# A change to a kernel

A Trainium2 kernel in raw Bass. Each change is traced through the code before it is run; then its result is given, and at the end why.

## The inputs

From the reference program:

~~~python
kernel_name = 'mk_sandwich_d1_jaxref_r8_c92947'
_drawn_inputs = setup_inputs
def setup_inputs(seed: int=0):
    np.random.seed(seed)
    _w = jnp.asarray
    def _L0_attn_setup():
        import jax, jax.numpy as jnp
        import numpy as np
        import math
        B, T, D = (4, 512, 256)
        H = 16
        HD = D // H
        L = 64
        K_TOP = 4
        key = jax.random.key(seed)
        ks = jax.random.split(key, 10)
        lim = 1.0 / math.sqrt(D)
        u = lambda k, shape: jax.random.uniform(k, shape, jnp.float32, -lim, lim)
        return {'hidden_states': jax.random.normal(ks[0], (B, T, D), jnp.float32), 'Wq': u(ks[1], (D, D)), 'bq': u(ks[2], (D,)), 'Wk': u(ks[3], (D, D)), 'bk': u(ks[4], (D,)), 'Wv': u(ks[5], (D, D)), 'bv': u(ks[6], (D,)), 'Wo': u(ks[7], (D, D)), 'bo': u(ks[8], (D,)), 'latent_keys': jax.random.normal(ks[9], (L, D), jnp.float32) * 0.1}
    _L0_attn_in = _L0_attn_setup()
    def _L0_ffn_setup():
        import jax, jax.numpy as jnp
        import numpy as np
        HIDDEN = 256
        INTER = 688
        LUT_SIZE = 16
        def _ghost_linear(x, idx, lut):
            w = lut[idx]
            return jnp.einsum('bsh,oh->bso', x, w)
        key = jax.random.key(seed)
        k_x, k_lut, k_g, k_u, k_d = jax.random.split(key, 5)
        x = jax.random.normal(k_x, (2, 512, HIDDEN), dtype=jnp.float32)
        lut = jax.random.normal(k_lut, (LUT_SIZE,), dtype=jnp.float32) * 0.02
        gate_idx = jax.random.randint(k_g, (INTER, HIDDEN), 0, LUT_SIZE, dtype=jnp.int32)
        up_idx = jax.random.randint(k_u, (INTER, HIDDEN), 0, LUT_SIZE, dtype=jnp.int32)
        down_idx = jax.random.randint(k_d, (HIDDEN, INTER), 0, LUT_SIZE, dtype=jnp.int32)
        return {'x': x, 'lut': lut, 'gate_idx': gate_idx, 'up_idx': up_idx, 'down_idx': down_idx}
    _L0_ffn_in = _L0_ffn_setup()
    _d = {'L0_attn_hidden_states': _L0_attn_in['hidden_states'], 'L0_attn_Wq': _L0_attn_in['Wq'], 'L0_attn_bq': _L0_attn_in['bq'], 'L0_attn_Wk': _L0_attn_in['Wk'], 'L0_attn_bk': _L0_attn_in['bk'], 'L0_attn_Wv': _L0_attn_in['Wv'], 'L0_attn_bv': _L0_attn_in['bv'], 'L0_attn_Wo': _L0_attn_in['Wo'], 'L0_attn_bo': _L0_attn_in['bo'], 'L0_attn_latent_keys': _L0_attn_in['latent_keys'], 'L0_ffn_lut': _L0_ffn_in['lut'], 'L0_ffn_gate_idx': _L0_ffn_in['gate_idx'], 'L0_ffn_up_idx': _L0_ffn_in['up_idx'], 'L0_ffn_down_idx': _L0_ffn_in['down_idx']}
    _x0 = _d['L0_attn_hidden_states']
    _d['L0_attn_hidden_states'] = jax.random.normal(jax.random.fold_in(jax.random.key(seed), 1), (1, 2048, 256), dtype=_x0.dtype)
    del _x0
    return _d
def setup_inputs(seed=0):
    import zlib
    import numpy as np
    out = dict(_drawn_inputs(seed))
    spreads = {}
    factors = {'L0_attn_bq': 2.692}
    for name, (base, spread) in spreads.items():
        noise = np.random.default_rng([zlib.crc32(name.encode()), seed]).standard_normal(out[name].shape)
        drawn = base * np.exp(spread * noise) if base else spread * noise
        out[name] = jnp.asarray(drawn.astype(out[name].dtype))
    for name, factor in factors.items():
        out[name] = (out[name] * factor).astype(out[name].dtype)
    return out
~~~

## The kernel

This version passes the check below. Parts that the changes do not touch are left out, as marked.

~~~python
from contextlib import ExitStack
import concourse.bass as bass
from concourse import mybir
F32 = mybir.dt.float32
F32R = mybir.dt.float32r
I32 = mybir.dt.int32
ALU = mybir.AluOpType
ACT = mybir.ActivationFunctionType
AX_X = mybir.AxisListType.X
P = 128
T = 2048
D = 256
H = 16
# ... lines 14 to 17 left out
LUT = 16
EPS = 1e-5
KC = D // P
NT = 2
G = T // (NT * P)
GT = NT * P
HC = H // KC
J = H * L // P
LROW = L + K_TOP
FC = INTER // P
TAIL = INTER - FC * P
TU = 64
NC = FC + 1
GUW = FC * 2 * P + P
WALL = KC * GUW + NC * D
SENTINEL = 3.0e38
MARK = -3.0e38
PIECES = [(i * GUW // 4, GUW // 4) for i in range(4 * KC)] + [(KC * GUW + i * NC * D // 4, NC * D // 4) for i in range(4)]
PW = max(w for _, w in PIECES)
def build(nc, x_d, wq_d, bq_d, wv_d, bv_d, wo_d, bo_d, lat_d, latT_d, lut_d, gi_d, ui_d, di_d, out_d):
    ctx = ExitStack()
    with ctx:
        def sb(name, shape, dt=F32):
            return ctx.enter_context(nc.sbuf_tensor(name, shape, dt))
        def sem(name):
            return ctx.enter_context(nc.semaphore(name))
        x = sb("x", [P, G * NT, D])
        ident = sb("ident", [P, P])
# ... lines 46 to 52 left out
        whi = sb("whi", [P, 3, KC, D], F32R)
        wlo = sb("wlo", [P, 3, KC, D], F32R)
# ... lines 55 to 59 left out
        dn, y = late[:, 0:NT, :], late[:, NT:2 * NT, :]
        lb32 = late[:, :, :].rearrange("p (c t) d -> p c (t d)", c=KC)
        lbhi = sb("lbhi", [P, KC, HC * L], F32R)
        lblo = sb("lblo", [P, KC, HC * L], F32R)
        lw = sb("lw", [P, J, 2 * HD])
        lut = sb("lut", [P, LUT])
        dlut = sb("dlut", [P, LUT // 2])
        idx = sb("idx", [P, WALL], I32)
        bits = sb("bits", [P, 4, PW], I32)
        cand = sb("cand", [P, LUT // 2, PW])
        fhi = sb("fhi", [P, WALL], F32R)
        flo = sb("flo", [P, WALL], F32R)
# ... lines 72 to 78 left out
        xn = sb("xn", [P, NT, D])
        xThi = sb("xThi", [P, KC, GT], F32R)
        xTlo = sb("xTlo", [P, KC, GT], F32R)
        qhi = sb("qhi", [P, KC, GT], F32R)
        qlo = sb("qlo", [P, KC, GT], F32R)
        lg = [sb(f"lg{t}", [P, H, LROW]) for t in range(NT)]
        rep = [sb(f"rep{t}", [P, H, LROW]) for t in range(NT)]
        m8 = [sb(f"m8_{t}", [P, H, 8]) for t in range(NT)]
        e4 = [sb(f"e4_{t}", [P, H, K_TOP]) for t in range(NT)]
        w4 = [sb(f"w4_{t}", [P, H, K_TOP]) for t in range(NT)]
        s4 = [sb(f"s4_{t}", [P, H]) for t in range(NT)]
        r4 = [sb(f"r4_{t}", [P, H]) for t in range(NT)]
        pr = [sb(f"pr{t}", [P, H, L]) for t in range(NT)]
        mk = [sb(f"mk{t}", [P, H, L]) for t in range(NT)]
# ... lines 93 to 99 stand in the diff
        th = sb("th", [P, 2, GT])
        ga = sb("ga", [P, 2, GT])
        h32 = sb("h32", [P, 2, GT])
        hhi = sb("hhi", [P, NC, GT], F32R)
        hlo = sb("hlo", [P, NC, GT], F32R)
        LP = [ctx.enter_context(nc.psum_tensor(f"LP{t}", [P, H * L], F32)) for t in range(NT)]
        GU = [ctx.enter_context(nc.psum_tensor(f"GU{i}", [P, 2, GT], F32)) for i in range(2)]
        X = ctx.enter_context(nc.psum_tensor("X", [P, KC, GT], F32))
        Y = ctx.enter_context(nc.psum_tensor("Y", [P, NT, D], F32))
# ... lines 109 to 112 left out
        s_i = sem("indices_loaded")
# ... lines 114 to 117 left out
        s_dl = sem("lut_steps_made")
        s_bit = sem("index_bits_made")
        s_cand = sem("lut_candidates_made")
        s_sel = sem("lut_selected")
        s_sel_step = sem("lut_level_selected")
        s_fhi = sem("ffn_weights_hi_made")
        s_flo = sem("ffn_weights_lo_made")
# ... lines 125 to 130 left out
        s_xn = sem("xn_made")
        s_xT = sem("xT_in_psum")
        s_xThi = sem("xT_hi")
        s_xTlo = sem("xT_lo")
# ... lines 135 to 142 left out
        s_w4 = sem("top_exps")
        s_s4 = sem("top_sums")
        s_r4 = sem("top_reciprocals")
        s_sh = sem("logits_shifted")
        s_ex = sem("exps")
        s_mk = sem("masks")
        s_pr = sem("probs")
        s_pT = sem("pT_in_psum")
# ... lines 151 to 155 left out
        s_an = sem("attn_out_normed")
        s_x2 = sem("residual_made")
        s_rn = sem("residual_normed")
        s_rT = sem("rT_in_psum")
        s_rThi = sem("rT_hi")
        s_rTlo = sem("rT_lo")
# ... lines 162 to 165 left out
        s_hhi = sem("h_hi")
        s_hlo = sem("h_lo")
        s_dn = sem("down_in_psum")
        s_dnn = sem("down_normed")
        s_y = sem("out_made")
        s_out = sem("out_stored")
        N_LB = HC + 2
# ... lines 173 to 178 stand in the diff
            xg = x_d.rearrange("(g t p) d -> g p t d", p=P, t=NT)
            sp.dma_start(x[:, 0:NT, :], xg[0]).then_inc(s_x0, 16)
            sp.dma_start(w32[:, 0, :, :], wq_d.rearrange("(c p) n -> p c n", p=P)).then_inc(s_w, 16)
# ... lines 182 to 184 left out
            for h in range(HC):
                sp.dma_start(lb32[h * HD:(h + 1) * HD, :, h * L:(h + 1) * L],
                             latT_d.rearrange("(c h d) l -> h d c l", c=KC, h=HC)[h]).then_inc(s_lb, 16)
# ... lines 188 to 193 left out
            for g in range(1, G):
                sp.dma_start(x[:, g * NT:(g + 1) * NT, :], xg[g]).then_inc(s_xr, 16)
            def store(g):
                sp.wait_ge(s_y, g + 1)
                sp.dma_start(out_d[bass.ds(g * GT, GT), :].rearrange("(t p) d -> p t d", p=P), y[:, :, :])\
                  .then_inc(s_out, 16)
            with sp.Fori(0, G) as g:
                store(g)
            sp.wait_ge(s_out, 16 * (G + 1))
        @block.tensor
        def _(pe):
            def split3(out, lhs, rhs, first, last, skip=False):
                (lh, ll), (rh, rl) = lhs, rhs
# ... lines 207 to 218 stand in the diff
                    for c in range(KC):
                        last = split3(GU[0][:, m, :],
# ... lines 221 to 226 stand in the diff
                    for c in range(KC):
                        last = split3(LP[t][:, c * HC * L:(c + 1) * HC * L],
# ... lines 229 to 254 stand in the diff
                    for c in range(KC):
# ... lines 256 to 267 stand in the diff
                for f in range(NC):
                    if f >= 2:
                        pe.wait_ge(s_h, NC * g + f - 1)
                    if f < FC:
                        for u in range(2):
                            for c in range(KC):
                                at = c * GUW + (2 * f + u) * P
                                last = split3(GU[f % 2][:, u, :], [w[:, at:at + P] for w in (fhi, flo)],
                                              [w[:, c, :] for w in (rThi, rTlo)], c == 0, c == KC - 1)
                    else:
                        for c in range(KC):
                            at = c * GUW + 2 * FC * P
# ... lines 280 to 286 stand in the diff
                    pe.wait_ge(s_hlo, NC * g + f + 1)
                    at = KC * GUW + f * D
                    for t in range(NT):
                        last = split3(Y[:, t, :], [w[0:rows, f, t * P:(t + 1) * P] for w in (hhi, hlo)],
# ... lines 291 to 316 stand in the diff
            act.wait_ge(s_pad, 3)
            for c in range(KC):
                at = c * GUW
                pair = idx[:, at:at + 2 * FC * P].rearrange("p (f u n) -> p f u n", u=2, n=P)
                for u, src in ((0, gi_d), (1, ui_d)):
                    rows = src[c * P:(c + 1) * P, :]
                    act.dma_start(pair[:, :, u, :], rows[:, 0:FC * P].rearrange("p (f n) -> p f n", n=P))\
                       .then_inc(s_i, 16)
                    act.dma_start(idx[:, at + 2 * FC * P + u * TU:at + 2 * FC * P + u * TU + TAIL],
                                  rows[:, FC * P:INTER]).then_inc(s_i, 16)
            at = KC * GUW
# ... lines 328 to 346 stand in the diff
                    last = act.activation(qhi[:, m, :], GU[0][:, m, :], ACT.Identity, bias=bqv[:, 0, m:m + 1])
# ... lines 348 to 355 stand in the diff
                act.wait_ge(s_sh, NT * g + t + 1)
                act.activation(pr[t][:, :, :], pr[t][:, :, :], ACT.Exp, scale=HD ** -0.5).then_inc(s_ex, 1)
            def top_exps(g, t):
                act.wait_ge(s_e4, NT * g + t + 1)
                act.activation(w4[t][:, :, :], e4[t][:, :, :], ACT.Exp, scale=HD ** -0.5).then_inc(s_w4, 1)
            def probs_turned(g, t):
                act.wait_ge(s_pT, NT * g + t + 1)
                act.activation(pT[:, :, t * P:(t + 1) * P], LP[t][:, :].rearrange("p (j n) -> p j n", n=P), ACT.Copy)\
                   .then_inc(s_pTs, 1)
            def attn(g):
                act.wait_ge(s_a, g + 1)
                for m in range(KC):
# ... lines 368 to 379 stand in the diff
                act.activation(th[0:rows, f % 2, :], GU[f % 2][0:rows, 0, :], ACT.Tanh, scale=0.5).then_inc(s_th, 1)
            def h_hi(g, f):
                rows = P if f < FC else TAIL
# ... lines 383 to 392 stand in the diff
            for i in range(3):
# ... lines 394 to 454 stand in the diff
                dve.memset(spare[:, :], 0.0)
            def stats(k, src, g):
                for t in range(NT):
                    last = dve.bn_stats(st[k][:, t, :], src(t))
                last.then_inc(s_st[k], 1)
                dve.wait_ge(s_st[k], g + 1)
                held()
                for t in range(NT):
# ... lines 463 to 476 stand in the diff
            def low(dst, src, hi, done):
# ... lines 478 to 484 stand in the diff
                dve.wait_ge(s_qhi, g + 1)
                for m in range(KC):
                    last = biased_low(qlo[:, m, :], GU[0][:, m, :], bqv[:, 0, m:m + 1], qhi[:, m, :])
                last.then_inc(s_qlo, 1)
            def attn(g):
                dve.wait_ge(s_ahi, g + 1)
                for m in range(KC):
                    last = biased_low(alo[:, m, :], X[:, m, :], bqv[:, 1, m:m + 1], ahi[:, m, :])
# ... lines 493 to 503 stand in the diff
                if b == H:
                    last.then_inc(s_top, 1)
            def mark(g, t, a=0, b=H):
                for h in range(a, b):
                    last = dve.match_replace(rep[t][:, h, :], m8[t][:, h, :], lg[t][:, h, :], MARK)
                if b == H:
                    last.then_inc(s_rep, 1)
            def shift_top(g, t):
                dve.wait_ge(s_top, NT * g + t + 1)
                dve.tensor_tensor(e4[t][:, :, :], m8[t][:, :, K_TOP:2 * K_TOP],
                                  m8[t][:, :, K_TOP:K_TOP + 1].broadcast_to([P, H, K_TOP]), ALU.subtract)\
                   .then_inc(s_e4, 1)
            def masks(g, t):
                dve.wait_ge(s_w4, NT * g + t + 1)
                dve.tensor_reduce(s4[t][:, :], w4[t][:, :, :], AX_X, ALU.add).then_inc(s_s4, 1)
                dve.wait_ge(s_s4, NT * g + t + 1)
# ... lines 520 to 526 stand in the diff
            def gate(g, f):
                rows, at, u = (P, 0, 1) if f < FC else (TAIL, TU, 0)
                dve.wait_ge(s_th, NC * g + f + 1)
                dve.scalar_tensor_tensor(ga[0:rows, f % 2, :], th[0:rows, f % 2, :], 1.0, GU[f % 2][0:rows, 0, :],
                                         ALU.add, ALU.mult).then_inc(s_ga, 1)
                dve.wait_ge(s_ga, NC * g + f + 1)
                if f >= 2:
                    dve.wait_ge(s_hhi, NC * g + f - 1)
                    dve.wait_ge(s_hlo, NC * g + f - 1)
                dve.tensor_tensor(h32[0:rows, f % 2, :], ga[0:rows, f % 2, :],
                                  GU[f % 2][at:at + rows, u, :], ALU.mult).then_inc(s_h, 1)
            dve.wait_ge(s_x0, 16)
            stats_x(0)
            dve.wait_ge(s_whi, 1)
            low(lblo[:, :, :], lb32[:, :, :], lbhi[:, :, :], s_wlo)
            for i in range(3):
                dve.wait_ge(s_whi, i + 2)
# ... lines 544 to 630 stand in the diff
            pool.memset(lw[:, :, :], 0.0).then_inc(s_pad, 1)
            for c in range(KC):
                pool.memset(idx[:, c * GUW + 2 * FC * P:(c + 1) * GUW], 0)
            pool.memset(idx[:, KC * GUW + FC * D:WALL], 0).then_inc(s_pad, 2)
# ... lines 635 to 640 left out
            pool.memset(ident[:, :], 0.0).then_inc(s_cst, 1)
            pool.wait_ge(s_cst, 1)
            pool.affine_select(out=ident[:, :], in_=ident[:, :], compare_op=ALU.not_equal, fill=1.0,
                               base=0, pattern=[[-1, P]], channel_multiplier=1).then_inc(s_cst, 1)
            pool.wait_ge(s_cst, 2)
            def rstds(k, g):
                pool.wait_ge(s_mv[k], g + 1)
                pool.tensor_tensor(ve[k][:, :], mv[k][:, :, 1], eps[:, :], ALU.add).then_inc(s_ve[k], 1)
                pool.wait_ge(s_ve[k], g + 1)
                pool.tensor_tensor(rstd[k][:, :], ve[k][:, :], half[:, :], ALU.pow).then_inc(s_rs[k], 1)
                pool.wait_ge(s_rs[k], g + 1)
# ... lines 652 to 664 stand in the diff
            def probs(g, t):
                pool.wait_ge(s_ex, NT * g + t + 1)
                pool.wait_ge(s_mk, NT * g + t + 1)
                pool.tensor_tensor(pr[t][:, :, :], pr[t][:, :, :], mk[t][:, :, :], ALU.mult).then_inc(s_pr, 1)
            def h_lo(g, f):
                rows = P if f < FC else TAIL
                pool.wait_ge(s_hhi, NC * g + f + 1)
                pool.tensor_tensor(hlo[0:rows, f, :], h32[0:rows, f % 2, :], hhi[0:rows, f, :].bitcast(F32),
                                   ALU.subtract).then_inc(s_hlo, 1)
# ... lines 674 to 711 stand in the diff
    from concourse.bass_utils import run_bass_kernel_spmd
    def a(name):
# ... lines 714 to 727 left out
    out = nc.dram_tensor("out", (T, D), F32, kind="ExternalOutput").ap()
    build(nc, *args, out)
    r = run_bass_kernel_spmd(nc, [arrays], core_ids=[0])
    return r.results[0]["out"].reshape(1, T, D)
~~~

## The check

Each version is built for the chip and then run in the instruction-level simulator with its race detector on. The run must end, and the outputs must be finite and agree with the reference within bounds. A version can fail by a data race, a semaphore race, a deadlock, NaN or inf, wrong values, a read of memory that it has not written, or a refusal by the build. The simulator fills memory that was never written with NaN and refuses most reads of bytes that still belong to an earlier tile.

## Change 1, to the kernel above

~~~diff
--- before.py
+++ after.py
@@ -93,7 +93,6 @@
         ahi = sb("ahi", [P, KC, GT], F32R)
         alo = sb("alo", [P, KC, GT], F32R)
         an = sb("an", [P, NT, D])
-        x2 = sb("x2", [P, NT, D])
         rn = sb("rn", [P, NT, D])
         rThi = sb("rThi", [P, KC, GT], F32R)
         rTlo = sb("rTlo", [P, KC, GT], F32R)
@@ -173,6 +172,10 @@
         def after(eng, s, value):
             if not isinstance(value, int) or value > 0:
                 eng.wait_ge(s, value)
+        def tile_of(buffer, g, t):
+            if isinstance(g, int):
+                return buffer[:, NT * g + t, :]
+            return buffer[:, bass.ds(NT * g + t, 1), :].rearrange("p a d -> p (a d)")
         block = ctx.enter_context(nc.Block())
         @block.sync
         def _(sp):
@@ -207,12 +210,18 @@
                 pe.matmul(out, lh, rh, start=first, stop=False, skip_group_check=skip)
                 pe.matmul(out, lh, rl, start=False, stop=False, skip_group_check=skip)
                 return pe.matmul(out, ll, rh, start=False, stop=last, skip_group_check=skip)
-            def front(g):
-                pe.wait_ge(s_xn, g + 1)
+            def turn(src, done):
                 for t in range(NT):
                     for c in range(KC):
-                        last = pe.transpose(X[:, c, t * P:(t + 1) * P], xn[:, t, c * P:(c + 1) * P], ident[:, :])
-                last.then_inc(s_xT, 1)
+                        last = pe.transpose(GU[1][:, c, t * P:(t + 1) * P], src[:, t, c * P:(c + 1) * P], ident[:, :])
+                last.then_inc(done, 1)
+            def turn_x(g):
+                pe.wait_ge(s_xn, g + 1)
+                turn(xn, s_xT)
+            def turn_residual(g):
+                pe.wait_ge(s_rn, g + 1)
+                turn(rn, s_rT)
+            def q(g):
                 pe.wait_ge(s_xThi, g + 1)
                 pe.wait_ge(s_xTlo, g + 1)
                 for m in range(KC):
@@ -221,6 +230,12 @@
                                       [w[:, 0, c, m * P:(m + 1) * P] for w in (whi, wlo)],
                                       [w[:, c, :] for w in (xThi, xTlo)], c == 0, c == KC - 1)
                 last.then_inc(s_q, 1)
+            def v(g):
+                for m in range(KC):
+                    for c in range(KC):
+                        split3(X[:, m, :], [w[:, 1, c, m * P:(m + 1) * P] for w in (whi, wlo)],
+                               [w[:, c, :] for w in (xThi, xTlo)], m == 0 and c == 0, False, skip=True)
+            def logits(g):
                 pe.wait_ge(s_qhi, g + 1)
                 pe.wait_ge(s_qlo, g + 1)
                 for t in range(NT):
@@ -229,26 +244,24 @@
                                       [w[:, c, t * P:(t + 1) * P] for w in (qhi, qlo)],
                                       [w[:, c, :] for w in (lbhi, lblo)], True, True)
                     last.then_inc(s_l, 1)
-            def attend(g):
-                for m in range(KC):
-                    for c in range(KC):
-                        split3(X[:, m, :], [w[:, 1, c, m * P:(m + 1) * P] for w in (whi, wlo)],
-                               [w[:, c, :] for w in (xThi, xTlo)], m == 0 and c == 0, False, skip=True)
+            def turn_probs(g):
                 for t in range(NT):
                     pe.wait_ge(s_pr, NT * g + t + 1)
                     for j in range(J):
                         last = pe.transpose(LP[t][:, j * P:(j + 1) * P],
                                             pr[t][:, 2 * j:2 * j + 2, :].rearrange("p h l -> p (h l)"), ident[:, :])
                     last.then_inc(s_pT, 1)
+            def weigh(g):
                 pe.wait_ge(s_pTs, NT * g + NT)
                 for j in range(J):
                     r, m = 32 * (j % 4), j // 4
                     last = pe.matmul(X[r:r + 2 * HD, m, :], lw[:, j, :], pT[:, j, :], start=False,
                                      stop=True, skip_group_check=True)
                 last.then_inc(s_a, 1)
+            def attn_out(g):
                 pe.wait_ge(s_ahi, g + 1)
                 pe.wait_ge(s_alo, g + 1)
-                after(pe, s_dnn, g)
+                after(pe, s_dnn, g - 1)
                 for t in range(NT):
                     pe.matmul(Y[:, t, :], ones[:, :], bohi[:, :], start=True, stop=False)
                     pe.matmul(Y[:, t, :], ones[:, :], bolo[:, :], start=False, stop=False)
@@ -256,12 +269,6 @@
                         last = split3(Y[:, t, :], [w[:, c, t * P:(t + 1) * P] for w in (ahi, alo)],
                                       [w[:, 2, c, :] for w in (whi, wlo)], False, c == KC - 1)
                 last.then_inc(s_o, 1)
-            def turn_residual(g):
-                pe.wait_ge(s_rn, g + 1)
-                for t in range(NT):
-                    for c in range(KC):
-                        last = pe.transpose(X[:, c, t * P:(t + 1) * P], rn[:, t, c * P:(c + 1) * P], ident[:, :])
-                last.then_inc(s_rT, 1)
             def gate_up(g):
                 pe.wait_ge(s_rThi, g + 1)
                 pe.wait_ge(s_rTlo, g + 1)
@@ -280,7 +287,9 @@
                             last = split3(GU[f % 2][:, 0, :], [w[:, at:at + P] for w in (fhi, flo)],
                                           [w[:, c, :] for w in (rThi, rTlo)], c == 0, c == KC - 1)
                     last.then_inc(s_gu, 1)
-            def down(g):
+            def down(g, after_attn):
+                if after_attn:
+                    pe.wait_ge(s_an, g + 2)
                 for f in range(NC):
                     rows = P if f < FC else TAIL
                     pe.wait_ge(s_hhi, NC * g + f + 1)
@@ -291,26 +300,39 @@
                                       [w[0:rows, at:at + D] for w in (fhi, flo)], f == 0 and t == 0, f == NC - 1,
                                       skip=True)
                 last.then_inc(s_dn, 1)
-            def body(g):
-                front(g + 1)
-                turn_residual(g)
-                gate_up(g)
-                down(g)
-                attend(g + 1)
+            def body(g, ffn=True, attn=True, front=True):
+                if attn:
+                    turn_probs(g + 1)
+                if front:
+                    turn_x(g + 2)
+                if attn:
+                    weigh(g + 1)
+                if front:
+                    q(g + 2)
+                if attn:
+                    attn_out(g + 1)
+                if front:
+                    logits(g + 2)
+                if ffn:
+                    turn_residual(g)
+                if front:
+                    v(g + 2)
+                if ffn:
+                    gate_up(g)
+                    down(g, attn)
             pe.wait_ge(s_cst, 2)
             pe.wait_ge(s_whi, 5)
             pe.wait_ge(s_wlo, 5)
             pe.wait_ge(s_lb, 16 * N_LB)
-            front(0)
-            attend(0)
+            body(-2, ffn=False, attn=False)
+            body(-1, ffn=False)
             pe.wait_ge(s_fhi, len(PIECES))
             pe.wait_ge(s_flo, len(PIECES))
-            with pe.Fori(0, G - 2) as g:
+            body(0)
+            with pe.Fori(1, G - 2) as g:
                 body(g)
-            body(G - 2)
-            turn_residual(G - 1)
-            gate_up(G - 1)
-            down(G - 1)
+            body(G - 2, front=False)
+            body(G - 1, attn=False, front=False)
         @block.scalar
         def _(act):
             act.dma_start(lut[:, :], lut_d.rearrange("(a n) -> a n", a=1).broadcast_to([P, LUT])).then_inc(s_i, 16)
@@ -328,19 +350,17 @@
             act.dma_start(idx[:, at:at + FC * D].rearrange("p (f n) -> p f n", n=D),
                           di_d[0:FC * P, :].rearrange("(f p) n -> p f n", p=P)).then_inc(s_i, 16)
             act.dma_start(idx[0:TAIL, at + FC * D:at + NC * D], di_d[FC * P:INTER, :]).then_inc(s_i, 16)
-            def apply(k, dst, src, g, done, tiles):
+            def apply(k, dst, src, g, done):
                 act.wait_ge(s_nb[k], g + 1)
                 for t in range(NT):
                     last = act.activation(dst[:, t, :], src(t), ACT.Identity, bias=nb[k][:, t:t + 1],
                                           scale=rstd[k][:, t:t + 1])
                 last.then_inc(done, 1)
             def norm_x(g):
-                after(act, s_xT, g)
-                apply("x", xn, lambda t: x[:, NT * g + t, :] if isinstance(g, int)
-                      else x[:, bass.ds(NT * g + t, 1), :].rearrange("p a d -> p (a d)"), g, s_xn, None)
+                apply("x", xn, lambda t: tile_of(x, g, t), g, s_xn)
             def xT(g):
                 act.wait_ge(s_xT, g + 1)
-                act.activation(xThi[:, :, :], X[:, :, :], ACT.Copy).then_inc(s_xThi, 1)
+                act.activation(xThi[:, :, :], GU[1][:, :, :], ACT.Copy).then_inc(s_xThi, 1)
             def q(g):
                 act.wait_ge(s_q, g + 1)
                 for m in range(KC):
@@ -348,8 +368,6 @@
                 last.then_inc(s_qhi, 1)
             def logits(g, t):
                 act.wait_ge(s_l, NT * g + t + 1)
-                after(act, s_mk, NT * (g - 1) + t + 1)
-                after(act, s_sh, NT * (g - 1) + t + 1)
                 act.activation(lg[t][:, :, 0:L], LP[t][:, :].rearrange("p (h l) -> p h l", l=L), ACT.Copy)\
                    .then_inc(s_lg, 1)
             def exps(g, t):
@@ -368,12 +386,12 @@
                     last = act.activation(ahi[:, m, :], X[:, m, :], ACT.Identity, bias=bqv[:, 1, m:m + 1])
                 last.then_inc(s_ahi, 1)
             def norm_attn(g):
-                apply("a", an, lambda t: Y[:, t, :], g, s_an, None)
+                apply("a", an, lambda t: Y[:, t, :], g, s_an)
             def norm_residual(g):
-                apply("r", rn, lambda t: x2[:, t, :], g, s_rn, None)
+                apply("r", rn, lambda t: tile_of(x, g, t), g, s_rn)
             def rT(g):
                 act.wait_ge(s_rT, g + 1)
-                act.activation(rThi[:, :, :], X[:, :, :], ACT.Copy).then_inc(s_rThi, 1)
+                act.activation(rThi[:, :, :], GU[1][:, :, :], ACT.Copy).then_inc(s_rThi, 1)
             def tanh(g, f):
                 rows = P if f < FC else TAIL
                 act.wait_ge(s_gu, NC * g + f + 1)
@@ -383,10 +401,7 @@
                 act.wait_ge(s_h, NC * g + f + 1)
                 act.activation(hhi[0:rows, f, :], h32[0:rows, f % 2, :], ACT.Copy).then_inc(s_hhi, 1)
             def norm_down(g):
-                apply("d", dn, lambda t: Y[:, t, :], g, s_dnn, None)
-            def front_part(g):
-                xT(g)
-                q(g)
+                apply("d", dn, lambda t: Y[:, t, :], g, s_dnn)
             act.wait_ge(s_w, 16 * 6)
             act.wait_ge(s_lb, 16 * N_LB)
             act.activation(lbhi[:, :, :], lb32[:, :, :], ACT.Copy).then_inc(s_whi, 1)
@@ -394,61 +409,71 @@
                 act.activation(whi[:, i, :, :], w32[:, i, :, :], ACT.Copy).then_inc(s_whi, 1)
             act.activation(bohi[:, :], bo32[:, :], ACT.Copy).then_inc(s_whi, 1)
             norm_x(0)
-            xT(0)
-            q(0)
-            logits(0, 0)
-            logits(0, 1)
-            exps(0, 0)
-            top_exps(0, 0)
-            exps(0, 1)
-            top_exps(0, 1)
-            norm_x(1)
-            probs_turned(0, 0)
-            probs_turned(0, 1)
-            attn(0)
-            for i, (a, w) in enumerate(PIECES):
-                act.wait_ge(s_bit, i + 1)
-                for j in range(LUT // 2):
-                    last = act.activation(cand[:, j, 0:w], bits[:, 0, 0:w], ACT.Identity,
-                                          bias=lut[:, 2 * j:2 * j + 1], scale=dlut[:, j:j + 1])
-                last.then_inc(s_cand, 1)
-                act.wait_ge(s_sel, i + 1)
-                act.activation(fhi[:, a:a + w], cand[:, 0, 0:w], ACT.Copy, scale=1.0 if a < KC * GUW else 0.5)\
-                   .then_inc(s_fhi, 1)
-            def body(g, front=True, ahead=True):
-                if front:
-                    xT(g + 1)
-                norm_attn(g)
-                if front:
-                    q(g + 1)
-                    logits(g + 1, 0)
-                norm_residual(g)
-                if front:
-                    logits(g + 1, 1)
-                rT(g)
-                if front:
-                    top_exps(g + 1, 0)
-                    exps(g + 1, 0)
-                tanh(g, 0)
-                for f in range(1, NC):
-                    tanh(g, f)
-                    h_hi(g, f - 1)
-                    if front and f == 3:
-                        top_exps(g + 1, 1)
-                        exps(g + 1, 1)
-                h_hi(g, NC - 1)
-                if ahead:
-                    norm_x(g + 2)
-                if front:
+            def ffn_weights(pieces):
+                for i in pieces:
+                    a, w = PIECES[i]
+                    act.wait_ge(s_bit, i + 1)
+                    for j in range(LUT // 2):
+                        last = act.activation(cand[:, j, 0:w], bits[:, 0, 0:w], ACT.Identity,
+                                              bias=lut[:, 2 * j:2 * j + 1], scale=dlut[:, j:j + 1])
+                    last.then_inc(s_cand, 1)
+                    act.wait_ge(s_sel, i + 1)
+                    act.activation(fhi[:, a:a + w], cand[:, 0, 0:w], ACT.Copy, scale=1.0 if a < KC * GUW else 0.5)\
+                       .then_inc(s_fhi, 1)
+            def body(g, ffn=True, attn_=True, front=True, ahead=True):
+                if attn_:
                     probs_turned(g + 1, 0)
                     probs_turned(g + 1, 1)
-                norm_down(g)
-                if front:
+                if front:
+                    xT(g + 2)
+                if attn_:
                     attn(g + 1)
-            with act.Fori(0, G - 2) as g:
+                if front:
+                    q(g + 2)
+                if ffn and not front:
+                    rT(g)
+                if attn_:
+                    norm_attn(g + 1)
+                if front:
+                    logits(g + 2, 0)
+                    logits(g + 2, 1)
+                if ffn and front:
+                    rT(g)
+                if front and not ffn:
+                    top_exps(g + 2, 0)
+                    exps(g + 2, 0)
+                    top_exps(g + 2, 1)
+                    exps(g + 2, 1)
+                if ffn:
+                    tanh(g, 0)
+                    for f in range(1, NC):
+                        tanh(g, f)
+                        h_hi(g, f - 1)
+                        if front and f == 1:
+                            top_exps(g + 2, 0)
+                            exps(g + 2, 0)
+                        if attn_ and f == 3:
+                            norm_residual(g + 1)
+                    h_hi(g, NC - 1)
+                elif attn_:
+                    norm_residual(g + 1)
+                if front and ffn:
+                    top_exps(g + 2, 1)
+                    exps(g + 2, 1)
+                if ahead:
+                    norm_x(g + 3)
+                if ffn:
+                    norm_down(g)
+            body(-2, ffn=False, attn_=False)
+            ffn_weights(range(0, len(PIECES) // 2))
+            body(-1, ffn=False)
+            ffn_weights(range(len(PIECES) // 2, len(PIECES)))
+            body(0)
+            with act.Fori(1, G - 3) as g:
                 body(g)
-            body(G - 2, ahead=False)
-            body(G - 1, front=False, ahead=False)
+            body(G - 3, ahead=False)
+            body(G - 2, front=False, ahead=False)
+            body(G - 1, attn_=False, front=False, ahead=False)
         @block.vector
         def _(dve):
             def held():
@@ -463,14 +488,13 @@
                     last = dve.bn_aggr(mv[k][:, t, :], st[k][:, t, :])
                 last.then_inc(s_mv[k], 1)
             def stats_x(g):
-                stats("x", lambda t: x[:, NT * g + t, :] if isinstance(g, int)
-                      else x[:, bass.ds(NT * g + t, 1), :].rearrange("p a d -> p (a d)"), g)
+                stats("x", lambda t: tile_of(x, g, t), g)
             def stats_attn(g):
                 dve.wait_ge(s_o, g + 1)
                 stats("a", lambda t: Y[:, t, :], g)
             def stats_residual(g):
                 dve.wait_ge(s_x2, g + 1)
-                stats("r", lambda t: x2[:, t, :], g)
+                stats("r", lambda t: tile_of(x, g, t), g)
             def stats_down(g):
                 dve.wait_ge(s_dn, g + 1)
                 stats("d", lambda t: Y[:, t, :], g)
@@ -478,7 +502,7 @@
                 return dve.tensor_tensor(dst, src, hi.bitcast(F32), ALU.subtract).then_inc(done, 1)
             def xT(g):
                 dve.wait_ge(s_xThi, g + 1)
-                low(xTlo[:, :, :], X[:, :, :], xThi[:, :, :], s_xTlo)
+                low(xTlo[:, :, :], GU[1][:, :, :], xThi[:, :, :], s_xTlo)
             def biased_low(dst, src, bias, hi):
                 return dve.scalar_tensor_tensor(dst, src, bias, hi.bitcast(F32), ALU.add, ALU.subtract)
             def q(g):
@@ -493,11 +517,10 @@
                 last.then_inc(s_alo, 1)
             def rT(g):
                 dve.wait_ge(s_rThi, g + 1)
-                low(rTlo[:, :, :], X[:, :, :], rThi[:, :, :], s_rTlo)
+                low(rTlo[:, :, :], GU[1][:, :, :], rThi[:, :, :], s_rTlo)
             def top(g, t, a=0, b=H):
                 if a == 0:
                     dve.wait_ge(s_lg, NT * g + t + 1)
-                    after(dve, s_sh, NT * (g - 1) + t + 1)
                     held()
                 for h in range(a, b):
                     last = dve.max(m8[t][:, h, :], lg[t][:, h, :])
@@ -520,7 +543,6 @@
                 dve.reciprocal(r4[t][:, :], s4[t][:, :]).then_inc(s_r4, 1)
                 dve.wait_ge(s_r4, NT * g + t + 1)
                 dve.wait_ge(s_rep, NT * g + t + 1)
-                after(dve, s_pr, NT * (g - 1) + t + 1)
                 dve.scalar_tensor_tensor(mk[t][:, :, :], rep[t][:, :, 0:L], MARK,
                                          r4[t][:, :].rearrange("p (h a) -> p h a", a=1).broadcast_to([P, H, L]),
                                          ALU.is_equal, ALU.mult).then_inc(s_mk, 1)
@@ -544,87 +566,96 @@
                 low(wlo[:, i, :, :], w32[:, i, :, :], whi[:, i, :, :], s_wlo)
             dve.wait_ge(s_whi, 5)
             low(bolo[:, :], bo32[:, :], bohi[:, :], s_wlo)
-            xT(0)
-            q(0)
-            top(0, 0)
-            shift_top(0, 0)
-            mark(0, 0)
-            masks(0, 0)
-            top(0, 1)
-            shift_top(0, 1)
-            mark(0, 1)
-            masks(0, 1)
+            pairs = lut[:, :].rearrange("p (j e) -> p j e", e=2)
+            def ffn_weights(pieces):
+                if pieces[0] == 0:
+                    dve.wait_ge(s_i, 16 * (3 + 4 * KC))
+                    dve.tensor_tensor(dlut[:, :], pairs[:, :, 1], pairs[:, :, 0], ALU.subtract).then_inc(s_dl, 1)
+                    dve.wait_ge(s_dl, 1)
+                for i in pieces:
+                    a, w = PIECES[i]
+                    if i:
+                        dve.wait_ge(s_fhi, i)
+                    for b in range(4):
+                        last = dve.tensor_scalar(bits[:, b, 0:w], idx[:, a:a + w], 1 << b, None, ALU.bitwise_and)
+                    last.then_inc(s_bit, 1)
+                    dve.wait_ge(s_bit, i + 1)
+                    dve.wait_ge(s_cand, i + 1)
+                    for b in range(1, 4):
+                        step = 1 << (b - 1)
+                        for j in range(0, LUT // 2, 2 * step):
+                            last = dve.copy_predicated(cand[:, j, 0:w], bits[:, b, 0:w], cand[:, j + step, 0:w])
+                        if b < 3:
+                            last.then_inc(s_sel_step, 1)
+                            dve.wait_ge(s_sel_step, 2 * i + b)
+                    last.then_inc(s_sel, 1)
+                    dve.wait_ge(s_sel, i + 1)
+                    dve.wait_ge(s_fhi, i + 1)
+                    dve.scalar_tensor_tensor(flo[:, a:a + w], cand[:, 0, 0:w], 1.0 if a < KC * GUW else 0.5,
+                                             fhi[:, a:a + w].bitcast(F32), ALU.mult, ALU.subtract).then_inc(s_flo, 1)
+                    dve.wait_ge(s_flo, i + 1)
+            def body(g, ffn=True, attn_=True, front=True, ahead=True):
+                if front:
+                    xT(g + 2)
+                if attn_:
+                    attn(g + 1)
+                if front:
+                    q(g + 2)
+                if ffn and not front:
+                    rT(g)
+                if attn_:
+                    stats_attn(g + 1)
+                if front:
+                    top(g + 2, 0)
+                    shift_top(g + 2, 0)
+                if ffn and front:
+                    rT(g)
+                if front:
+                    mark(g + 2, 0)
+                if attn_ and front:
+                    stats_residual(g + 1)
+                if front:
+                    masks(g + 2, 0)
+                if ffn:
+                    gate(g, 0)
+                if front:
+                    top(g + 2, 1, 0, HC)
+                if ffn:
+                    gate(g, 1)
+                if attn_ and not front:
+                    stats_residual(g + 1)
+                if front:
+                    top(g + 2, 1, HC, H)
+                    shift_top(g + 2, 1)
+                if ffn:
+                    gate(g, 2)
+                if front:
+                    mark(g + 2, 1, 0, HC)
+                if ffn:
+                    gate(g, 3)
+                if front:
+                    mark(g + 2, 1, HC, H)
+                if ffn:
+                    gate(g, 4)
+                if front:
+                    masks(g + 2, 1)
+                if ffn:
+                    gate(g, 5)
+                if ahead:
+                    stats_x(g + 3)
+                if ffn:
+                    stats_down(g)
             dve.wait_ge(s_xr, 16 * (G - 1))
-            stats_x(1)
-            attn(0)
-            dve.wait_ge(s_i, 16 * (3 + 4 * KC))
-            pairs = lut[:, :].rearrange("p (j e) -> p j e", e=2)
-            dve.tensor_tensor(dlut[:, :], pairs[:, :, 1], pairs[:, :, 0], ALU.subtract).then_inc(s_dl, 1)
-            n_sel = 0
-            for i, (a, w) in enumerate(PIECES):
-                if i:
-                    dve.wait_ge(s_fhi, i)
-                dve.wait_ge(s_sel, i) if i else None
-                for b in range(4):
-                    last = dve.tensor_scalar(bits[:, b, 0:w], idx[:, a:a + w], 1 << b, None, ALU.bitwise_and)
-                if i == 0:
-                    dve.wait_ge(s_dl, 1)
-                last.then_inc(s_bit, 1)
-                dve.wait_ge(s_bit, i + 1)
-                dve.wait_ge(s_cand, i + 1)
-                for b in range(1, 4):
-                    step = 1 << (b - 1)
-                    for j in range(0, LUT // 2, 2 * step):
-                        last = dve.copy_predicated(cand[:, j, 0:w], bits[:, b, 0:w], cand[:, j + step, 0:w])
-                        n_sel += 1
-                    if b < 3:
-                        last.then_inc(s_sel_step, 1)
-                        dve.wait_ge(s_sel_step, 2 * i + b)
-                last.then_inc(s_sel, 1)
-                dve.wait_ge(s_sel, i + 1)
-                dve.wait_ge(s_fhi, i + 1)
-                dve.scalar_tensor_tensor(flo[:, a:a + w], cand[:, 0, 0:w], 1.0 if a < KC * GUW else 0.5,
-                                         fhi[:, a:a + w].bitcast(F32), ALU.mult, ALU.subtract).then_inc(s_flo, 1)
-                dve.wait_ge(s_flo, i + 1)
-            def body(g, front=True, ahead=True):
-                if front:
-                    xT(g + 1)
-                stats_attn(g)
-                if front:
-                    q(g + 1)
-                    top(g + 1, 0)
-                    shift_top(g + 1, 0)
-                stats_residual(g)
-                if front:
-                    mark(g + 1, 0)
-                rT(g)
-                if front:
-                    masks(g + 1, 0)
-                    top(g + 1, 1, 0, HC)
-                gate(g, 0)
-                if front:
-                    top(g + 1, 1, HC, H)
-                    shift_top(g + 1, 1)
-                gate(g, 1)
-                if front:
-                    mark(g + 1, 1, 0, HC)
-                gate(g, 2)
-                if front:
-                    mark(g + 1, 1, HC, H)
-                gate(g, 3)
-                if front:
-                    masks(g + 1, 1)
-                gate(g, 4)
-                gate(g, 5)
-                if ahead:
-                    stats_x(g + 2)
-                stats_down(g)
-                if front:
-                    attn(g + 1)
-            with dve.Fori(0, G - 2) as g:
+            body(-2, ffn=False, attn_=False)
+            ffn_weights(range(0, len(PIECES) // 2))
+            body(-1, ffn=False)
+            ffn_weights(range(len(PIECES) // 2, len(PIECES)))
+            body(0)
+            with dve.Fori(1, G - 3) as g:
                 body(g)
-            body(G - 2, ahead=False)
-            body(G - 1, front=False, ahead=False)
+            body(G - 3, ahead=False)
+            body(G - 2, front=False, ahead=False)
+            body(G - 1, attn_=False, front=False, ahead=False)
         @block.gpsimd
         def _(pool):
             pool.memset(lb32[:, :, :], 0.0)
@@ -652,13 +683,13 @@
                 pool.tensor_tensor(mr[k][:, :], mv[k][:, :, 0], rstd[k][:, :], ALU.mult).then_inc(s_mr[k], 1)
                 pool.wait_ge(s_mr[k], g + 1)
                 pool.tensor_tensor(nb[k][:, :], mr[k][:, :], minus[:, :], ALU.mult).then_inc(s_nb[k], 1)
+            def rows_of(g):
+                return x[:, NT * g:NT * g + NT, :] if isinstance(g, int) else x[:, bass.ds(NT * g, NT), :]
             def residual(g):
                 pool.wait_ge(s_an, g + 1)
-                src = x[:, NT * g:NT * g + NT, :] if isinstance(g, int) else x[:, bass.ds(NT * g, NT), :]
-                pool.tensor_tensor(x2[:, :, :], an[:, :, :], src, ALU.add).then_inc(s_x2, 1)
+                pool.tensor_tensor(rows_of(g), an[:, :, :], rows_of(g), ALU.add).then_inc(s_x2, 1)
             def shift(g, t):
                 pool.wait_ge(s_top, NT * g + t + 1)
-                after(pool, s_pT, NT * (g - 1) + t + 1)
                 pool.tensor_tensor(pr[t][:, :, :], lg[t][:, :, 0:L],
                                    m8[t][:, :, K_TOP:K_TOP + 1].broadcast_to([P, H, L]), ALU.subtract)\
                     .then_inc(s_sh, 1)
@@ -674,38 +705,41 @@
             def output(g):
                 pool.wait_ge(s_dnn, g + 1)
                 pool.wait_ge(s_out, 16 * (g + 1))
-                pool.tensor_tensor(y[:, :, :], dn[:, :, :], x2[:, :, :], ALU.add).then_inc(s_y, 1)
+                pool.tensor_tensor(y[:, :, :], dn[:, :, :], rows_of(g), ALU.add).then_inc(s_y, 1)
+            def body(g, ffn=True, attn=True, front=True, ahead=True):
+                if attn:
+                    rstds("a", g + 1)
+                    residual(g + 1)
+                if front:
+                    shift(g + 2, 0)
+                if attn:
+                    rstds("r", g + 1)
+                if front:
+                    probs(g + 2, 0)
+                if ffn:
+                    h_lo(g, 0)
+                    h_lo(g, 1)
+                if front:
+                    shift(g + 2, 1)
+                if ffn:
+                    for f in range(2, NC):
+                        h_lo(g, f)
+                if front:
+                    probs(g + 2, 1)
+                if ahead:
+                    rstds("x", g + 3)
+                if ffn:
+                    rstds("d", g)
+                    output(g)
             rstds("x", 0)
-            shift(0, 0)
-            probs(0, 0)
-            shift(0, 1)
-            probs(0, 1)
-            rstds("x", 1)
-            def body(g, front=True, ahead=True):
-                rstds("a", g)
-                residual(g)
-                rstds("r", g)
-                if front:
-                    shift(g + 1, 0)
-                    probs(g + 1, 0)
-                h_lo(g, 0)
-                h_lo(g, 1)
-                if front:
-                    shift(g + 1, 1)
-                h_lo(g, 2)
-                h_lo(g, 3)
-                if front:
-                    probs(g + 1, 1)
-                h_lo(g, 4)
-                h_lo(g, 5)
-                if ahead:
-                    rstds("x", g + 2)
-                rstds("d", g)
-                output(g)
-            with pool.Fori(0, G - 2) as g:
+            body(-2, ffn=False, attn=False)
+            body(-1, ffn=False)
+            body(0)
+            with pool.Fori(1, G - 3) as g:
                 body(g)
-            body(G - 2, ahead=False)
-            body(G - 1, front=False, ahead=False)
+            body(G - 3, ahead=False)
+            body(G - 2, front=False, ahead=False)
+            body(G - 1, attn=False, front=False, ahead=False)
 def kernel(**inputs):
     import numpy as np
     import concourse.bacc as bacc
~~~

### Trace

1. The diff, hunk by hunk.
 - SBUF: `x2` is removed. `tile_of` is added and slices a buffer by int or by register.
 - PE: `front`/`attend` are split into `turn_x`, `q`, `v`, `logits`, `turn_probs`, `weigh` and `attn_out`. The transposes of xn and rn move from bank X to bank GU[1]. `attn_out` now waits for `s_dnn` at g-1, and `down` waits for `s_an` at g+2. The body spans ffn(g), attn(g+1) and front(g+2).
 - ACT: the waits on `s_xT` in `norm_x` and on `s_mk` and `s_sh` in `logits` go. xT and rT read GU[1]. `ffn_weights` runs in two halves. The body has a new order.
 - DVE: the waits on `s_sh` in `top` and on `s_pr` in `masks` go. The weights are halved here too, and the body has a new order.
 - Pool: the residual is added in place into x. The `s_pT` wait in `shift` goes. The body has a new order.

2. Constants: G = 8, INTER = 688, so FC = 5, TAIL = 48, NC = 6, and there are 12 pieces. PSUM holds LP0 (2 banks), LP1 (2), GU0, GU1, X and Y, 8 banks in all. SBUF shrinks.

3. GU[1] is now shared. Can `turn_x(g+2)` overwrite the f=5 gate output of g-1? `down(g-1)` on PE waited for `s_hhi` and `s_hlo` at f=5, which follow `s_h`, hence gate(5) and its tanh. `turn_residual(g)` comes after `q(g+2)`, which waited for `s_xThi` and `s_xTlo`. `gate_up` f=1 comes after `s_rThi` and `s_rTlo`. GU[0] is covered by the `s_qhi`/`s_qlo` waits in `logits`. These are ordered.

4. X and Y.
 - `v(g+2)` starts the X bank after `attn_out(g+1)` waited for `s_ahi` and `s_alo`, so both readers are done.
 - Y at `attn_out(g+1)` waits for `s_dnn` >= g, which is norm_down(g-1), the last `down` before it.
 - In body(0) that value is 0 and is skipped, and there is no `down(-1)`. Is norm_attn(0) finished before attn_out(1)? `turn_probs(1)` needs `s_pr`, and pool's probs(1,0) follows `residual(0)`, which waited for `s_an` >= 1. Closed.
 - `down(7, False)` has no `s_an` wait. `gate_up(7)` waits for `s_rThi` >= 8, and ACT issues rT(7) after norm_down(6). The Trainium skill states that the ACT queue is strict FIFO.

5. Removed waits. `lg`, `m8`, `mk` and `pr` of g+2 are all written downstream of `logits(g+2)` on PE. That follows `turn_probs(g+1)`, which waited for `s_pr` of both tiles, and `s_pr` follows `s_ex` (hence `s_sh`) and `s_mk`. `xn` is rewritten by norm_x(g+3) after ACT's own `xT(g+2)` waited for `s_xT`. These close.

6. x in place. `residual(g+1)` overwrites rows that norm_x(g+1) and stats_x(g+1) read bodies earlier. `s_x2` gates stats_residual, and `nb["r"]` gates norm_residual. `output(g)` follows `rstds("r", g)`, which waited on statistics taken after `s_x2`. Closed.

7. The prologue, for progress.
 - Body(-2), ACT: xT(0), q(0), logits(0,*), then the `front and not ffn` block (top_exps and exps for both tiles), norm_x(1). DVE: top(0,0), shift_top, mark, masks(0,0), then the same for t=1. masks(0,0) waits for `s_w4` >= 1, and ACT gives it as soon as `s_e4` is 1. It proceeds.
 - ffn_weights 0..5: `s_bit`, `s_cand`, `s_sel`, `s_fhi` and `s_flo` step alternately, and `s_dl` is waited for before `s_bit`. It proceeds.
 - Body(-1): `ffn` is false, so the same ACT block issues top_exps(1,0) and top_exps(1,1) without any gate. `s_w4` reaches 4. norm_residual(0) runs through the `elif`. It proceeds, and pieces 6..11 follow.

8. Body(0) has every flag true. Does each engine's new order still interleave? DVE, in code order after `rT(0)`:
 - `mark(g + 2, 0)`, `stats_residual(g + 1)`, `masks(g + 2, 0)`, and only then `gate(g, 0)`.
 - `masks(2, 0)` begins with `dve.wait_ge(s_w4, NT * g + t + 1)`, that is `s_w4` >= 5.

 ACT, after `rT(0)`:
 - The `front and not ffn` block is skipped, as `ffn` is true.
 - `tanh(0, 0)`, then at f=1: `tanh(0, 1)`, `h_hi(0, 0)`, and only then `top_exps(2, 0)` under `if front and f == 1`.
 - `h_hi(0, 0)` begins with `act.wait_ge(s_h, NC * g + f + 1)`, that is `s_h` >= 1.

9. Can either wait be met another way? `s_h` is incremented only by the last instruction of `gate`, and the first `gate` of the whole run is `gate(0, 0)`, which stands after `masks(2, 0)` on DVE. `s_w4` is incremented only in `top_exps`. Four calls have been issued by then (g=0 and g=1, two tiles each), so it stands at 4. The fifth is `top_exps(2, 0)`, behind `h_hi(0, 0)` on ACT. Each engine issues its own stream in order, so neither wait can be stepped over.

10. Is the order of the wait inside `h_hi` certain? Its printed lines show the wait first, then the copy of `h32` into `hhi`. The old ACT body placed top_exps(g+1,0) before `tanh(g, 0)`, so the old `masks` before `gate(g, 0)` was fed. In the new body the ACT call has moved behind `h_hi(g, 0)`, while DVE keeps `masks(g+2, 0)` ahead of `gate(g, 0)`. The cycle is: DVE waits for `s_w4` = 5 from ACT, and ACT waits for `s_h` = 1 from DVE.

11. The rest of body(0) is stuck behind it. PE stops at `gate_up` f=2 on `s_h` >= 1, and pool stops at probs(2,0) on `s_ex` >= 5. No other engine produces either value.

12. Weighing: banks, removed waits and the in-place x close on printed lines, and no earlier race appears in bodies -2 and -1. The cycle in body(0) holds on every schedule, because both sides are fixed program order with fixed counts. The forecast is a hang in body(0), with ACT in `h_hi(0, 0)` and DVE in `masks(2, 0)`.

Verdict before the run: it deadlocks (chance of passing: 3 in 100).

### Result

The version deadlocked.

~~~text
DeadlockException: Deadlock detected!
simulate(): machine quiescent with 54 timeline(s) still parked — deadlock:
  core 0 I-1236: parked on SemWait { wait: SyncWait { sync_type: semaphore, id: 174, ant_name: Some("h_made"), wait_mode: sem_ge_imm, wait_value: Some(1), wait_reg: None }, receive_overhead_ns: 8 }
  core 0 I-2067: parked on SemWait { wait: SyncWait { sync_type: semaphore, id: 152, ant_name: Some("top_exps"), wait_mode: sem_ge_imm, wait_value: Some(5), wait_reg: None }, receive_overhead_ns: 7 }
[cut]
~~~

## Trying a fix

Steps 8 to 10 found it: "top_exps" at 5 is DVE's `masks(2, 0)`; "h_made" at 1 fits `h_hi(0, 0)` (or PE); the message is cut. The same slip follows: `masks(g + 2, 1)` precedes `gate(g, 5)`, while ACT's `top_exps(g + 2, 1)` follows `h_hi(g, 5)`. Both pairs swap.

~~~diff
--- before.py
+++ after.py
@@ -615,8 +615,8 @@
                 if attn_ and front:
                     stats_residual(g + 1)
+                if ffn:
+                    gate(g, 0)
                 if front:
                     masks(g + 2, 0)
-                if ffn:
-                    gate(g, 0)
                 if front:
                     top(g + 2, 1, 0, HC)
@@ -638,8 +638,8 @@
                 if ffn:
                     gate(g, 4)
+                if ffn:
+                    gate(g, 5)
                 if front:
                     masks(g + 2, 1)
-                if ffn:
-                    gate(g, 5)
                 if ahead:
                     stats_x(g + 3)
~~~

`gate(g, 0)` now releases `h_hi(g, 0)` and then `top_exps(g + 2, 0)`; `gate(g, 5)` does the same for tile 1. Pool's `probs(g + 2, 0)` waits later, but only `gate(g, 2)` first needs `s_hlo`, so no new cycle appears. All semaphore totals and buffers stay the same. The remaining risk is a race or hang in the bodies that have not yet run, where several waits were removed. Chance of passing: 84 in 100.

The patched version passed the check.

The run confirms that the two swaps together leave no deadlock, race or wrong value in the simulator; the patched version was not run on a chip. No run tested the second swap alone. The patch cures the fault: it gives up `masks(g + 2, t)` running on DVE ahead of `gate(g, 0)` and `gate(g, 5)`. Another place is ACT, with each `top_exps` call ahead of the `h_hi` call that waits for that gate.

## Why change 1 failed

The rule comes from the code's waits: a call that waits must not stand ahead, in its own stream, of the call that lets the other engine reach the increment. The original ACT body kept this order for both tiles, with `top_exps(g + 1, 0)` before `tanh(g, 0)` and `top_exps(g + 1, 1)` at f=3.

The Trainium skill makes ACT and DVE queues strict FIFO and lists unsatisfiable semaphore waits as a hang cause, so a chip would hang too.

The trace in hindsight. Steps 8 and 9 decided it and hold. Step 11's PE wait recounts to 6·0+2−1 = 1 and pool's `s_ex` wait to 2·2+0+1 = 5.

In body(0) the trace followed only tile 0. It left out the later cycle in the same body, `masks(2, 1)` waiting for `s_w4` >= 6 while `top_exps(2, 1)` stands behind `h_hi(0, 5)`; the failing run stops before it. The passing run supports steps 3 to 6 in the simulator, since the patched version only moves DVE calls and changes none of the waits or banks that those steps cite.

To carry over. When a software-pipelined body is reordered on several engines, pair each wait with the call that raises its semaphore and compare what stands ahead of each in both engines' streams, for every tile and for every combination of flags with which the body is called.
